# A change to a kernel

A Trainium2 kernel in raw Bass. Each change is traced through the code before it is run; then its result is given, and at the end why.

## The inputs

From the reference program:

~~~python
kernel_name = 'mk_seq_postln_d1_jaxref_r8_83b021'
~~~

The reference program's inputs, by name, type and shape:

~~~text
L0_attn_embeddings: float32 [8, 512, 128]
L0_attn_W_Q: float32 [128, 128]
L0_attn_W_K: float32 [128, 128]
L0_attn_W_V: float32 [128, 128]
L0_ffn_gate_w: float32 [128, 8]
L0_ffn_gate_b: float32 [8]
L0_ffn_w1: float32 [8, 128, 512]
L0_ffn_b1: float32 [8, 512]
L0_ffn_w2: float32 [8, 512, 128]
L0_ffn_b2: float32 [8, 128]
L0_ffn_ln_g: float32 [128]
L0_ffn_ln_b: float32 [128]
~~~

## The kernel

This version passes the check below. Parts that the changes do not touch are left out, as marked.

~~~python
from contextlib import ExitStack
import concourse.bass as bass
from concourse import mybir
F32 = mybir.dt.float32
F16 = mybir.dt.float16
BF16 = mybir.dt.bfloat16
I32 = mybir.dt.int32
U32 = mybir.dt.uint32
U8 = mybir.dt.uint8
ALU = mybir.AluOpType
ACT = mybir.ActivationFunctionType
AX = mybir.AxisListType
P = 128
FIRST = 4
UNROLL = 8
LAG = 4
W1_LAG = 3
AHEAD = 3
W1_AHEAD = 2
TEMPERATURE = 0.9
EPS = 1e-5
BSCALE = 64.0
MASKED = -1e30
RSQRT_MAGIC = float(0x5F3759DF)
def moe_block(nc, emb, W_Q, W_K, W_V, gate_w, gate_b, w1, b1, w2, b2, ln_g, ln_b, out):
    B, S, D = emb.shape
    E, _, F = w1.shape
    TB = S // P
    NT = B * TB
    N = NT * P
    FC = F // P
    TOPK = 2
    SCALE = float(D) ** -0.5
    assert D == P and TB == 4 and E == 8
    HALF = TB // 2
    PARTS = (4 * 2, 6 * 2, 7 * 2, 7 * 2 + 1, 8 * 2)
    NP = len(PARTS)
    REGION = N + P
    SLOTS = REGION * E + (E - 1) * P
    J = N * TOPK // P + E - 1
    FULL = FIRST * TB * TOPK - (E - 1)
    WHOLE = [b * HALF * TOPK + E - 1 for b in PARTS]
    REST = J - FULL
    BODIES = -(-J // UNROLL)
    LAST = J - (BODIES - 1) * UNROLL
    BOUND = FULL // UNROLL
    PADS_IN = BOUND - 1
    BLOCKS = 2 * E - 1
    ROW = D + 2
    GATE, BACK = D, D + 1
    slots = nc.dram_tensor("slots", [SLOTS, ROW], F32, kind="Internal").ap()
    returned = nc.dram_tensor("returned", [TOPK * N + BLOCKS * P, D], F32, kind="Internal").ap()
    ctx = ExitStack()
    with ctx:
        def sb(name, shape, dt=F32):
            return ctx.enter_context(nc.sbuf_tensor(name, shape, dt))
        def sem(name):
            return ctx.enter_context(nc.semaphore(name))
# ... lines 59 to 62 left out
        before = sb("before", [P, P], F16)
# ... lines 64 to 77 left out
        OFF = [P * i * (i + 1) // 2 for i in range(TB + 1)]
# ... lines 79 to 100 left out
        both = sb("both", [P, 2, TB + 1, E], F16)
# ... lines 102 to 119 left out
        pad_at = sb("pad_at", [1, E], I32)
        expert_of = sb("expert_of", [1, LAG + J + 2], I32)
        row_of = sb("row_of", [1, J], I32)
        empty = sb("empty", [P, BLOCKS, ROW])
# ... lines 124 to 126 left out
        LO = 32
# ... lines 128 to 132 left out
        RING = 4
# ... lines 134 to 139 left out
        Y_RING = 16
        y = x[:, 0:Y_RING, :]
        EARLY = 4 * TB
# ... lines 143 to 147 left out
        bank = [ctx.enter_context(nc.psum_tensor(f"bank{i}", [P, 512], F32)) for i in range(8)]
# ... lines 149 to 152 left out
        def psT(s):
            return ps_of_step[(s - AHEAD) % 4][:, 0:P]
        def psT_of(j, s):
            return A0[:, j * P:(j + 1) * P] if isinstance(j, int) and j < AHEAD else psT(s)
        def psY(s):
            return ps_of_step[(s + LAG) % 4][:, P:P + D]
        prefix_psum = A1[:, P:P + (TB + 1) * E]
        const_ready = sem("const_ready")
# ... lines 161 to 179 left out
        gap_ready, egap_ready = sem("gap_ready"), sem("egap_ready")
        both_ready = sem("both_ready")
        route_psum, route_read = sem("route_psum"), sem("route_read")
        dispatch_ready, numbers_ready = sem("dispatch_ready"), sem("numbers_ready")
        pads_known = sem("pads_known")
        dispatched = [sem(f"dispatched{g}") for g in range(2)]
        padded_out = sem("padded_out")
        emptied = sem("emptied")
        bias_loaded, bias_ready = sem("bias_loaded"), sem("bias_ready")
        b1_psum, b1_ready = sem("b1_psum"), sem("b1_ready")
        slot_loaded = [sem(f"slot_loaded{s}") for s in range(UNROLL)]
        slot_read = sem("slot_read")
        wait_held = sem("wait_held")
        w1_ready = sem("w1_ready")
        w1_loaded = [sem(f"w1_loaded{s}") for s in range(UNROLL)]
        first_psum, step_done = sem("first_psum"), sem("step_done")
        slotT_ready, h_ready, y_ready = sem("slotT_ready"), sem("h_ready"), sem("y_ready")
        y_returned = [sem(f"y_returned{s}") for s in range(Y_RING)]
        pair_loaded = [sem(f"pair_loaded{b}") for b in range(B + 1)]
        normed, res_ready = sem("normed"), sem("res_ready")
        aggregated, rooted, scaled = sem("aggregated"), sem("rooted"), sem("scaled")
        late_ready = {b: sem(f"late_ready{b}") for b in (4, 5, 6, 7, 8)}
        stored = sem("stored")
        NCONST, FIRST_CONST = 13 + B, 4
        UNITS = 3
        UNIT = [(0, 1), (2,), (3,)]
        block = ctx.enter_context(nc.Block())
        def xn(t):
            return rows[:, 0, t, 0:D]
        def returns_to(end):
            return [16 * len(range(s, end, Y_RING)) for s in range(Y_RING)]
        LOAD_AT = {b: WHOLE[0] + 15 + b for b in range(4)} | {b: WHOLE[1] + 10 + b for b in (4, 5)}
        LN_B_AT = WHOLE[0] - 3
        FINAL_AT, FINAL_SHARE = WHOLE[0] + 7, 6
        NORM_FROM, NORM_AT, OUT_AT, ROOT_AT = 2 * TB, 55, 67, (52, 65)
        LAST_ACT = HALF // 2
        LAST_TILES = NT - HALF
        ROOTS = ((0, 4 * TB), (0, 6 * TB), (4 * TB, 6 * TB), (6 * TB, 7 * TB), (6 * TB, 7 * TB),
                 (7 * TB, LAST_TILES), (7 * TB, LAST_TILES), (LAST_TILES, NT), (LAST_TILES, NT))
        def root_tiles(r):
            return slice(*ROOTS[r])
        def tiles_of(b):
            return range(LAST_TILES, NT) if b == B else range(b * TB, LAST_TILES if b == B - 1 else (b + 1) * TB)
        @block.sync
        def _(sp):
            emb_t = emb.rearrange("b (t p) d -> b p t d", p=P)
            def load_x(b):
                sp.dma_start(x[:, b * TB:(b + 1) * TB, :], emb_t[b]).then_inc(x_loaded[b], 16)
            def copy_rows(b):
                tiles = slice(b * TB, (b + 1) * TB)
                sp.wait_ge(xn_ready, b + 1)
                sp.dma_start(rows[:, 1, tiles, 0:D], rows[:, 0, tiles, 0:D]).then_inc(rows_copied[b], 16)
            def fill_pads(e, at):
                sp.dma_start(slots[bass.ds(at, P), :], empty[:, e, :]).then_inc(padded_out, 16)
            def pad_rows():
                sp.wait_ge(pads_known, 1)
                _, at = nc.values_load_multi_w_load_instructions(
                    pad_at[0:1, :], engines=[mybir.EngineType.SP], min_val=0, max_val=SLOTS - P,
                    skip_runtime_bounds_check_because="a region has room for a tile behind its last row")
                return at
            def tile_rows(first, n):
                _, at = nc.values_load_multi_w_load_instructions(
                    row_of[0:1, bass.ds(first, n)], engines=[mybir.EngineType.SP], min_val=0, max_val=SLOTS - P,
                    skip_runtime_bounds_check_because="table_link() computes a tile's first row")
                return at
            def tile_experts(first, n):
                _, e = nc.values_load_multi_w_load_instructions(
                    expert_of[0:1, bass.ds(LAG + first, n)], engines=[mybir.EngineType.SP], min_val=0, max_val=E - 1,
                    skip_runtime_bounds_check_because="table_link() computes 0 .. E - 1")
                return e
            def load_w1(j, e):
                sp.wait_ge(step_done, j - UNROLL + 1)
                sp.dma_start(w1_now[:, j % UNROLL, :], w1[bass.ds(e, 1)].rearrange("a p f -> (a p) f")).then_inc(w1_loaded[j % UNROLL], 16)
            def load_slots(s, at):
                sp.dma_start(slot_x[:, s, :], slots[bass.ds(at, P), :]).then_inc(slot_loaded[s], 16)
            def load_pair(b):
                tiles, batch = tiles_of(b), min(b, B - 1)
                for k in range(TOPK):
                    back = returned[k * N + batch * S:k * N + (batch + 1) * S, :].rearrange("(p t) d -> p t d", p=P)
                    sp.dma_start(pair[:, k, tiles.start:tiles.stop, :],
                                 back[:, tiles.start - batch * TB:tiles.stop - batch * TB, :]).then_inc(pair_loaded[b], 16)
            def wait_whole(n):
                for r, done in enumerate(returns_to(WHOLE[n])):
                    sp.wait_ge(y_returned[r], done)
# ... lines 264 to 285 left out
            sp.wait_ge(numbers_ready, 1)
            first_rows = tile_rows(0, AHEAD + 1)
            sp.wait_ge(dispatched[0], 16 * TOPK * FIRST * TB)
            for s, at in enumerate(first_rows):
                load_slots(s, at)
            copy_rows(B - 3)
            for s, at in enumerate(tile_rows(AHEAD + 1, UNROLL - AHEAD - 1), AHEAD + 1):
                if s == AHEAD + 1:
                    sp.wait_ge(pT_ready, (B - 1) * UNITS + 1)
                elif s == AHEAD + 2:
                    sp.wait_ge(pT_ready, B * UNITS)
                elif s == AHEAD + 3:
                    copy_rows(B - 2)
                load_slots(s, at)
            def body(i):
                tiles = LAST if isinstance(i, int) and i == BODIES - 1 else UNROLL
                at = tile_rows(i * UNROLL, tiles)
                late = isinstance(i, int) and i >= BOUND
                first_w1 = max(i * UNROLL - W1_LAG, BOUND * UNROLL) if late else 0
                experts = tile_experts(first_w1, i * UNROLL + tiles - W1_LAG - first_w1) if late else []
                for s in range(tiles):
                    j = i * UNROLL + s
                    sp.wait_ge(slot_read, j - (UNROLL - 1))
                    sp.sem_inc(wait_held, 1)
                    if isinstance(i, int) and j == FULL:
                        sp.wait_ge(dispatched[1], 16 * TOPK * (B - FIRST) * TB)
                        sp.wait_ge(padded_out, 16 * E)
                        sp.wait_ge(emptied, 16)
                    load_slots(s, at[s])
                    if i == PADS_IN and s == tiles // 2 - 1:
                        pads = pad_rows()
                    if i == PADS_IN and s >= tiles // 2:
                        for e in (2 * s - tiles, 2 * s - tiles + 1):
                            fill_pads(e, pads[e])
                    if j == UNROLL + AHEAD + 2:
                        copy_rows(B - 1)
                    if late and j - W1_LAG >= BOUND * UNROLL:
                        load_w1(j - W1_LAG, experts[j - W1_LAG - first_w1])
                    for b, at_j in LOAD_AT.items():
                        if isinstance(i, int) and j == at_j:
                            if b in (0, FIRST):
                                wait_whole(0 if b < FIRST else 1)
                            load_pair(b)
            for i in range(1, BOUND):
# ... lines 330 to 350 left out
        def _(pe):
            def transpose_x(b):
                pe.wait_ge(x_loaded[b], 16)
                if b:
                    pe.wait_ge(v_ready, b)
                for t in range(TB):
                    m = nc.tensor.transpose(A0[:, t * P:(t + 1) * P], x[:, b * TB + t, :], ident[:])
                m.then_inc(xT_psum, 1)
            def project_g(b):
                pe.wait_ge(xT_ready, b + 1)
                nc.tensor.matmul(A0[:], mqk[:], xT[:], start=True, stop=True).then_inc(g_psum, 1)
            def project_v(b):
                pe.wait_ge(g_ready, b + 1)
                for t in range(TB):
                    m = nc.tensor.matmul(A0[:, t * P:(t + 1) * P], xT[:, t * P:(t + 1) * P], wv[:], start=True, stop=True)
                m.then_inc(v_psum, 1)
            def scores(b):
                pe.wait_ge(g_ready, b + 1)
                if b:
                    pe.wait_ge(probs_ready, b * UNITS)
                for u in range(UNITS):
                    for i in UNIT[u]:
                        nc.tensor.matmul(score[i], gT[:, i * P:(i + 1) * P], xT[:, 0:(i + 1) * P], start=True, stop=False)
                        m = nc.tensor.matmul(score[i][:, i * P:(i + 1) * P], ident_b[:], mask[:], start=False, stop=True)
                    m.then_inc(scores_psum, 1)
# ... lines 376 to 401 left out
            def transpose_xn(b):
                pe.wait_ge(xn_ready, b + 1)
                if b:
                    pe.wait_ge(logits_read, b)
                    pe.wait_ge(route_read, b)
                else:
                    pe.wait_ge(b1_ready, 1)
                for t in range(TB):
                    m = nc.tensor.transpose(A1[:, t * P:(t + 1) * P], xn(b * TB + t), ident[:])
                m.then_inc(xnT_psum, 1)
            def gate(b):
                pe.wait_ge(xnT_ready, b + 1)
                if b == 0:
                    pe.wait_ge(gate_loaded, 32)
                for t in range(TB):
                    m = nc.tensor.matmul(A1[:, t * E:(t + 1) * E], xnT[:, t * P:(t + 1) * P], gw[:], start=True, stop=True)
                m.then_inc(logits_psum, 1)
            def prefix_sums(b):
                pe.wait_ge(both_ready, b + 1)
                where = prefix_psum
                nc.tensor.matmul(where, before[:], both[:, b % 2, :, :].rearrange("p t e -> p (t e)"), start=True, stop=False)
                for t in range(TB):
                    m = nc.tensor.matmul(where[:, (t + 1) * E:].rearrange("p (t e) -> p t e", e=E), ones_h[:],
                                         both[:, b % 2, t:t + 1, :].broadcast_to([P, TB - t, E]),
                                         start=False, stop=(t == TB - 1))
                m.then_inc(route_psum, 1)
            def transpose_slots(i, s):
                pe.wait_ge(slot_loaded[s], i * 16 + 16)
                if not isinstance(i, int) or i * UNROLL + s - AHEAD >= LAG + 4:
                    pe.wait_ge(y_ready, i * UNROLL + (s - AHEAD - LAG - 3))
                return nc.tensor.transpose(psT_of(i if not isinstance(i, int) else i * UNROLL + s, s), slot_x[:, s, 0:D], ident[:])
            def step(b):
                transpose_x(b + 1)
                transpose_probs(b, 0)
                transpose_probs(b, 1)
                project_g(b + 1)
                if b == 2:
                    prefix_sums(0)
                weigh_values(b, 0)
                transpose_probs(b, 2)
                if b > 2:
                    prefix_sums(b - 2)
                scores(b + 1)
                weigh_values(b, 1)
                weigh_values(b, 2)
                if b:
                    transpose_xn(b - 1)
                project_v(b + 1)
                if b:
                    gate(b - 1)
            def last_step():
# ... lines 453 to 457 left out
                pe.wait_ge(v_ready, B)
                for s in range(AHEAD):
                    transpose_slots(0, s).then_inc(first_psum, 1)
                prefix_sums(b - 2)
                weigh_values(b, 1)
# ... lines 463 to 467 left out
                pe.wait_ge(attn_read, B)
                pe.wait_ge(slotT_ready, AHEAD)
                transpose_slots(0, AHEAD).then_inc(first_psum, 1)
                transpose_slots(0, AHEAD + 1).then_inc(first_psum, 1)
            def stay_awake(n):
                for _ in range(n):
                    nc.tensor.matmul(T0[:], idle[:, 0:P], idle[:], start=True, stop=True)
# ... lines 475 to 492 left out
            def one_hot(e):
                return by_expert[:].bitcast(U8)[:, bass.ds(e[1], 2 * P)].bitcast(F16)
            def expand(i, s, late):
                pe.wait_ge(slotT_ready, i * UNROLL + (s + 1))
                if late:
                    pe.wait_ge(w1_loaded[s], (i - BOUND) * 16 + 16)
                else:
                    pe.wait_ge(w1_ready, i * UNROLL + (s + 1))
                first = isinstance(i, int) and i == 0
                if not first or s > 2:
                    pe.wait_ge(h_ready, i * UNROLL + (s - 2))
                bank_ = psH_first[s] if first else psH[s % 4]
                for c in range(FC):
                    o, cols = bank_[:, c * P:(c + 1) * P], slice(c * P, (c + 1) * P)
                    m = nc.tensor.matmul(o, w1_now[:, s, cols], slot_xT[:, s % RING, :], start=True, stop=True)
                m.then_inc(step_done, 1)
            def contract(j, s, e):
                pe.wait_ge(h_ready, j + 1)
                if not isinstance(j, int) or j > 3:
                    pe.wait_ge(y_ready, j - 3)
                o = psY(s)
                nc.tensor.matmul(o, one_hot(e), bias[:], start=True, stop=False)
                for c in range(FC):
                    w2_c = w2_all[:].bitcast(U8)[:, 4 * c * D:][:, bass.ds(e[0], 4 * D)].bitcast(F32)
                    m = nc.tensor.matmul(o, h[:, s % RING, c * P:(c + 1) * P], w2_c, start=False, stop=(c == FC - 1))
                return m
            def expert_numbers(first, n):
                _, e = nc.values_load_multi_w_load_instructions(expert_of[0:1, bass.ds(first, n)],
                                                                engines=[mybir.EngineType.PE], min_val=0, max_val=E - 1,
                                                                skip_runtime_bounds_check_because="table_link() computes 0 .. E - 1")
                return [(pe.snap(k * (4 * FC * D)), pe.snap(k * (2 * P))) for k in e]
            FIRST_EXPANDED = 2
            def body(i, first=False, late=False, last=False):
                tiles = LAST if last else UNROLL
                e = expert_numbers(i * UNROLL, tiles + (1 if last else 0))
                for s in range(FIRST_EXPANDED if first else 0, tiles):
                    if s + AHEAD < tiles:
                        transpose_slots(i, s + AHEAD)
                    elif not last:
                        transpose_slots(i + 1, s + AHEAD - UNROLL)
                    if not first or s >= LAG:
                        contract(i * UNROLL + s - LAG, (s - LAG) % UNROLL, e[s])
                    if last and s == LAST - 1:
                        contract(J - LAG, (J - LAG) % UNROLL, e[s + 1]).then_inc(step_done, 1)
                    if not first and s == 3:
                        pe.wait_ge(route_read, B)
                    expand(i, s, late)
                    if first and s == 4:
                        prefix_sums(B - 2)
                    if first and s == 6:
                        transpose_xn(B - 1)
                    if first and s == 7:
                        gate(B - 1)
                    if isinstance(i, int) and (i, s) == (1, 1):
                        prefix_sums(B - 1)
            for b in range(B - 1):
                step(b)
            pe.wait_ge(ew_loaded, 16 * 2 * E)
            pe.wait_ge(const_ready, NCONST)
            pe.wait_ge(bias_ready, 5)
            pe.wait_ge(numbers_ready, 1)
            last_step()
            body(0, first=True)
            for i in range(1, BOUND):
                body(i)
            pe.wait_ge(numbers_ready, 2)
            with pe.Fori(BOUND, BODIES - 1) as i:
                body(i, late=True)
            body(BODIES - 1, late=True, last=True)
            e = expert_numbers(J, LAG)
            for s in range(1, LAG):
                contract(J - LAG + s, (J - LAG + s) % UNROLL, e[s]).then_inc(step_done, 1)
        @block.scalar
        def _(act):
            def copy_g(b):
                act.wait_ge(g_psum, b + 1)
                nc.scalar.activation(gT[:], A0[:], ACT.Copy).then_inc(g_ready, 1)
            def copy_v(b):
                act.wait_ge(v_psum, b + 1)
                nc.scalar.activation(v[:].rearrange("p t d -> p (t d)"), A0[:], ACT.Copy).then_inc(v_ready, 1)
            def copy_xnT(b):
                act.wait_ge(xnT_psum, b + 1)
                nc.scalar.activation(xnT[:], A1[:], ACT.Copy).then_inc(xnT_ready, 1)
            def copy_probsT(b, u):
                act.wait_ge(pT_psum, b * UNITS + (u + 1))
                a, n = OFF[UNIT[u][0]], OFF[UNIT[u][-1] + 1] - OFF[UNIT[u][0]]
                nc.scalar.activation(probsT[:, a:a + n], (T0, T1, T0)[u][:, 0:n], ACT.Copy).then_inc(pT_ready, 1)
            def normalise_x(b):
                act.wait_ge(rstd_ready, b + 1)
                for t in range(TB):
                    m = nc.scalar.activation(xn(b * TB + t), z[:, t, :], ACT.Identity, bias=shift[:, t:t + 1], scale=rstd[:, t:t + 1])
                m.then_inc(xn_ready, 1)
            def exponentials(b):
                for u in range(UNITS):
                    act.wait_ge(negmax_ready, b * UNITS + (u + 1))
                    for i in UNIT[u]:
                        col = slice(b * TB + i, b * TB + i + 1)
                        m = nc.scalar.activation(probs[:, OFF[i]:OFF[i + 1]], score[i], ACT.Exp,
                                                 bias=negmax[:, col], accum_out=rowsum[:, col])
                    m.then_inc(probs_ready, 1)
            def copy_xT(b):
                act.wait_ge(xT_psum, b + 1)
                nc.scalar.activation(xT[:], A0[:], ACT.Copy).then_inc(xT_ready, 1)
            def gate_tanh(b):
                tiles = slice(b * TB, (b + 1) * TB)
                act.wait_ge(gap_ready, b + 1)
                nc.scalar.activation(egap[:, tiles], gap[:, tiles], ACT.Tanh, scale=0.5 / TEMPERATURE).then_inc(egap_ready, 1)
            def step(b):
                copy_xT(b + 1)
                copy_probsT(b, 0)
                copy_probsT(b, 1)
                if b == 2:
                    gate_tanh(0)
                copy_g(b + 1)
                if b > 2:
                    gate_tanh(b - 2)
                copy_probsT(b, 2)
                if b:
                    normalise_x(b - 1)
                exponentials(b + 1)
                if b:
                    copy_xnT(b - 1)
                copy_v(b + 1)
            def last_step(e):
                b = B - 1
                copy_probsT(b, 0)
                copy_probsT(b, 1)
                take_w1(0, e[0])
                nc.scalar.activation(unused[:], ones[:, 0:1], ACT.Gelu)
                copy_probsT(b, 2)
                gate_tanh(b - 2)
                take_w1(1, e[1])
                normalise_x(b - 1)
                copy_xnT(b - 1)
            act.dma_start(x[:, 0:TB, :], emb[0].rearrange("(t p) d -> p t d", p=P)).then_inc(x_loaded[0], 16)
            act.wait_ge(ones_ready, 1)
            nc.scalar.activation(egap[:, 0:1], ones[:, 0:1], ACT.Exp)
            act.wait_ge(wT_psum, 1)
            nc.scalar.activation(wqkT[:], A1[:, 0:2 * P], ACT.Copy).then_inc(wT_ready, 1)
            copy_xT(0)
            act.wait_ge(m_psum, 1)
            nc.scalar.activation(mqk[:], A1[:, 2 * P:3 * P], ACT.Copy, scale=SCALE).then_inc(m_ready, 1)
            copy_g(0)
            copy_v(0)
            exponentials(0)
            for b in range(B - 1):
                step(b)
            def expert_numbers(first, n):
                _, e = nc.values_load_multi_w_load_instructions(expert_of[0:1, bass.ds(first, n)],
                                                                engines=[mybir.EngineType.Activation], min_val=0, max_val=E - 1,
                                                                skip_runtime_bounds_check_because="table_link() computes 0 .. E - 1")
                return e
            def take_w1(s, e):
                nc.scalar.activation(w1_now[:, s % UNROLL, :], w1_all[:, bass.ds(e, 1), :].rearrange("p a f -> p (a f)"),
                                     ACT.Copy).then_inc(w1_ready, 1)
            def gelu(j, s, first):
                act.wait_ge(step_done, j + 1 + (1 if isinstance(j, int) and j == J - 1 else 0))
                bank_ = psH_first[s] if isinstance(j, int) and j < UNROLL else psH[s % 4]
                for c in range(FC):
                    cols = slice(c * P, (c + 1) * P)
                    m = nc.scalar.activation(h[:, s % RING, cols], bank_[:, cols], ACT.Gelu,
                                             bias=b1_cols[:, c:][:, bass.ds(first, 1)])
                m.then_inc(h_ready, 1)
            def scale_and_shift(k):
                return nc.scalar.activation(pair[:, 1, k, :], pair[:, 0, k, :], ACT.Identity,
                                            bias=sum_shift[:, k:k + 1], scale=sum_rstd[:, k:k + 1])
            def normalise(t, done):
                scale_and_shift(t)
                scale_and_shift(t + 1).then_inc(done, 1)
            def take_root(r):
                act.wait_ge(aggregated, r + 1)
                tiles = root_tiles(r)
                nc.scalar.activation(sum_var[:, tiles].rearrange("p (t a) -> p t a", a=1), sum_moments[:, tiles, 1:2],
                                     ACT.Sqrt, bias=eps[:]).then_inc(rooted, 1)
            def normalise_late(b, r, done, n=TB):
                act.wait_ge(scaled, r + 1)
                for k in tiles_of(b)[0:n]:
                    m = scale_and_shift(k)
                m.then_inc(done, 1)
            def body(i, e=None, last=False):
                first = e is not None
                tiles = LAST if last else UNROLL
                late = isinstance(i, int) and i >= BOUND
                n = tiles + W1_AHEAD if not isinstance(i, int) or i < BOUND - 1 else tiles
                e = e or expert_numbers(i * UNROLL + LAG, n)
                for s in range(tiles):
                    if not late and s + W1_AHEAD < n:
                        take_w1(s + W1_AHEAD, e[s + W1_AHEAD])
                    gelu(i * UNROLL + s, s, act.snap(e[s] * FC))
                    if first and s == 3:
                        gate_tanh(B - 2)
                    if first and s == 4:
                        normalise_x(B - 1)
                    if first and s == 5:
                        copy_xnT(B - 1)
                    if (i, s) == (1, 1):
                        gate_tanh(B - 1)
                    if isinstance(i, int):
                        j = i * UNROLL + s
                        if j in ROOT_AT:
                            take_root(ROOT_AT.index(j))
                        if j in (NORM_AT, OUT_AT):
                            act.wait_ge(scaled, 1 if j == NORM_AT else 2)
                        t = NORM_FROM + 2 * (j - NORM_AT)
                        if NORM_FROM <= t < EARLY:
                            normalise(t, normed)
                        if j >= OUT_AT:
                            normalise(2 * (j - OUT_AT), res_ready)
            act.wait_ge(ew_loaded, 16 * 2 * E)
            act.wait_ge(b1_ready, 1)
            act.wait_ge(numbers_ready, 1)
            first_experts = expert_numbers(LAG, UNROLL + W1_AHEAD)
            last_step(first_experts)
            body(0, first_experts)
            for i in range(1, BODIES):
                if i == BOUND:
                    act.wait_ge(numbers_ready, 2)
                body(i, last=(i == BODIES - 1))
            take_root(2)
            for t in range(2 * (J - OUT_AT), EARLY, 2):
# ... lines 713 to 725 left out
        def _(dve):
            vec = nc.vector
            def maxima(b, u):
                dve.wait_ge(scores_psum, b * UNITS + (u + 1))
                for i in UNIT[u]:
                    m = vec.reduce_max(negmax[:, b * TB + i:b * TB + i + 1], score[i], AX.X, negate=True)
                m.then_inc(negmax_ready, 1)
            def residual(b):
                dve.wait_ge(attn_psum, b + 1)
                vec.reciprocal(rinv[:], rowsum[:, b * TB:(b + 1) * TB])
                dve.drain()
                if b:
                    dve.wait_ge(xn_ready, b)
                for t in range(TB):
                    m = vec.scalar_tensor_tensor(out=z[:, t, :], in0=O[:, t * P:(t + 1) * P], scalar=rinv[:, t:t + 1],
                                                 in1=x[:, b * TB + t, :], op0=ALU.mult, op1=ALU.add)
                m.then_inc(attn_read, 1)
            def rsqrt_step(i, r, variance, tmp):
# ... lines 744 to 753 left out
                elif i == 6:
                    vec.scalar_tensor_tensor(out=tmp, in0=tmp, scalar=-0.5 * 0.375 ** 3, in1=variance, op0=ALU.mult, op1=ALU.mult)
                else:
                    vec.scalar_tensor_tensor(out=r, in0=tmp, scalar=1.5 * 0.375, in1=r, op0=ALU.add, op1=ALU.mult)
            def add_ln_b(b):
                x1 = rows[:, 0, b * TB:(b + 1) * TB, 0:D]
                vec.tensor_tensor(x1, x1, lnb[:].rearrange("p (a d) -> p a d", a=1).broadcast_to([P, TB, D]), ALU.add)
            def copy_slots(j, s):
                if isinstance(j, int) and j < AHEAD:
                    dve.wait_ge(first_psum, AHEAD)
                elif isinstance(j, int) and j < AHEAD + 2:
                    dve.wait_ge(first_psum, j + 1)
                else:
                    dve.wait_ge(step_done, j - (AHEAD - 1))
                vec.tensor_copy(slot_back[:, bass.ds(j, 1)], slot_x[:, s % UNROLL, BACK:ROW])
                vec.tensor_copy(slot_gate[:, j % (2 * UNROLL):j % (2 * UNROLL) + 1], slot_x[:, s % UNROLL, GATE:BACK]).then_inc(slot_read, 1)
                vec.tensor_copy(slot_xT[:, s % RING, :], psT_of(j, s)).then_inc(slotT_ready, 1)
# ... lines 771 to 840 left out
            ROUTE_LINKS = 4
# ... lines 842 to 866 left out
            ONE_EXPERT = 65536.0
            REST_AT = {UNROLL + 3: (0, 1, 2, 3), UNROLL + 4: (4, 5), UNROLL + 5: (6, 7), UNROLL + 6: (8,),
                       UNROLL + 7: (9,), UNROLL + 8: (10, 11)}
            def tiles_by(n, m):
                return tile_start[:, 0:n].rearrange("p (t a) -> p t a", a=1).broadcast_to([1, n, m])
            def by_tiles(row, n, m):
                return row.rearrange("p (a e) -> p a e", a=1).broadcast_to([1, n, m])
            def split_found(first, n):
                vec.tensor_scalar(row_of[:, first:first + n], found[:, 0:n], 0xFFFF, None, ALU.bitwise_and)
                vec.tensor_scalar(expert_of[:, LAG + first:LAG + first + n], found[:, 0:n], 16, None,
                                  ALU.logical_shift_right).then_inc(numbers_ready, 1)
            def first_table(q):
# ... lines 879 to 894 left out
                elif q == 7:
                    vec.tensor_tensor(found[:, 0:FULL], steps[:, 0:FULL], tile_start[:, 0:FULL], ALU.add)
                else:
                    split_found(0, FULL)
            def rest_table(q):
# ... lines 900 to 931 left out
                elif q == 10:
                    vec.scalar_tensor_tensor(out=found[:], in0=steps[:], scalar=part_at[:, 0:1], in1=tile_start[:],
                                             op0=ALU.add, op1=ALU.add)
                else:
                    split_found(FULL, REST)
            def step(b):
                if b == B - 1:
                    for s in range(AHEAD):
                        copy_slots(s, s)
                for u in range(UNITS):
                    if b < B - 1:
                        maxima(b + 1, u)
                    if b > 2:
                        dve.drain()
                        route_link(b - 2, u)
                if b > 2:
                    dve.drain()
                    route_link(b - 2, UNITS)
                residual(b)
                if b == 1:
                    norm_and_choose(1, norm=False)
                norm_and_choose(b, choose=b > 1, route=0 if b == 1 else None, table=b - 2 == FIRST - 1,
                                slots=(AHEAD, AHEAD + 1, AHEAD + 2) if b == B - 1 else None)
            def split_biases():
                dve.wait_ge(bias_loaded, 32)
                low = slice(LO, LO + E)
                vec.tensor_scalar(bias_f[low, :], bias_f[low, :], BSCALE, None, ALU.mult).then_inc(bias_ready, 1)
                vec.tensor_scalar(bias[0:E, :], bias_f[0:E, :], BSCALE, None, ALU.mult).then_inc(bias_ready, 1)
                dve.wait_ge(bias_ready, 2)
                vec.tensor_copy(bias_t[low, :], bias_f[low, :]).then_inc(bias_ready, 1)
                dve.wait_ge(bias_ready, 3)
                vec.tensor_tensor(bias[low, :], bias_f[low, :], bias_t[low, :], ALU.subtract).then_inc(bias_ready, 2)
# ... lines 964 to 968 left out
            vec.memset(eps[:], EPS)
            vec.memset(ones[:], 1.0).then_inc(ones_ready, 1)
            dve.wait_ge(ones_ready, 1)
            for u in range(UNITS):
                maxima(0, u)
            dve.wait_ge(const_ready, NCONST)
            split_biases()
            dve.wait_ge(b1_psum, 1)
            vec.tensor_copy(b1_cols[:], A1[:, 0:E * FC]).then_inc(b1_ready, 1)
            step(0)
            dve.wait_ge(gate_loaded, 32)
            for b in range(1, B):
                step(b)
            def weigh(i, s):
                j = i * UNROLL + s
                dve.wait_ge(step_done, j + LAG + (0 if j == J - LAG else 1))
                if j >= Y_RING:
                    dve.wait_ge(y_returned[j % Y_RING], 16 * (j // Y_RING))
                vec.tensor_scalar(y[:, j % Y_RING, :], psY(s), slot_gate[:, j % (2 * UNROLL):j % (2 * UNROLL) + 1], None, ALU.mult).then_inc(y_ready, 1)
            one = "p (t a) -> p t a"
            def over(row, n):
                return row[:].rearrange("p (a d) -> p a d", a=1).broadcast_to([P, n, D])
            def minus_mean_times_rstd(tiles):
                return vec.scalar_tensor_tensor(out=sum_shift[:, tiles].rearrange(one, a=1), in0=sum_moments[:, tiles, 0:1],
                                                scalar=-1.0, in1=sum_rstd[:, tiles].rearrange(one, a=1),
                                                op0=ALU.mult, op1=ALU.mult)
            def add_pair(b):
                tiles = slice(tiles_of(b).start, tiles_of(b).stop)
                dve.wait_ge(pair_loaded[b], 16 * TOPK)
                vec.tensor_tensor(pair[:, 0, tiles, :], pair[:, 0, tiles, :], pair[:, 1, tiles, :], ALU.add)
            def take_stats(b):
                for t in tiles_of(b):
                    vec.bn_stats(sum_stats[:, t, :], pair[:, 0, t, :])
            def aggregate(b):
                for t in tiles_of(b):
                    m = vec.bn_aggr(sum_moments[:, t, :], sum_stats[:, t, :])
                return m
            def times_g(b):
                z_ = pair[:, 1, b * TB:(b + 1) * TB, :]
                vec.tensor_tensor(z_, z_, over(lng, TB), ALU.mult)
            def plus_x(b):
                tiles = slice(b * TB, (b + 1) * TB)
                vec.tensor_tensor(pair[:, 0, tiles, :], pair[:, 1, tiles, :], rows[:, 0, tiles, 0:D], ALU.add)
            def finish_root(r, shifted=True):
                tiles = root_tiles(r)
                dve.wait_ge(rooted, r + 1)
                m = vec.reciprocal(sum_rstd[:, tiles], sum_var[:, tiles])
                if shifted:
                    dve.drain()
                    m = minus_mean_times_rstd(tiles)
                m.then_inc(scaled, 1)
            def centre_times_g(b):
                for t in tiles_of(b):
                    vec.scalar_tensor_tensor(out=pair[:, 1, t, :], in0=pair[:, 0, t, :], scalar=sum_moments[:, t, 0:1],
                                             in1=lng[:], op0=ALU.subtract, op1=ALU.mult)
            def times_rstd_plus_x(b):
                for t in tiles_of(b):
                    vec.scalar_tensor_tensor(out=pair[:, 0, t, :], in0=pair[:, 1, t, :], scalar=sum_rstd[:, t:t + 1],
                                             in1=rows[:, 0, t, 0:D], op0=ALU.mult, op1=ALU.add)
            def scale_first(b):
                dve.wait_ge(normed, (b - 1) * TB // 2)
                times_g(b)
            HEAD = [("add", 3), ("stats", 4), ("aggregate", 2)]
            FUSED = [("centre", 5), ("rescale", 5), ("stats", 4), ("aggregate", 2)]
            PLAIN = [("scale", 3), ("plus", 3), ("stats", 4), ("aggregate", 2)]
            FINAL = [(what, b, cost) for b in range(4) for what, cost in HEAD]
# ... lines 1035 to 1040 left out
            def finished_by(j):
                share, n = FINAL_SHARE * (j - FINAL_AT), 0
                while n < len(FINAL) and sum(cost for _, _, cost in FINAL[:n + 1]) <= share:
                    n += 1
                return n
            def final_unit(q):
                what, b, _ = FINAL[q]
# ... lines 1048 to 1063 left out
                elif what == "plus":
                    plus_x(b)
                else:
                    finish_root(b)
            def take_moments(b):
                dve.drain()
                take_stats(b)
                dve.drain()
                aggregate(b).then_inc(aggregated, 1)
# ... lines 1073 to 1085 left out
                    take_moments(b)
                    finish_root(2 * b - 10)
                    centre_times_g(b)
                    finish_root(2 * b - 9)
                    dve.drain()
                    times_rstd_plus_x(b)
                    take_moments(b)
                finish_root(8)
                dve.drain()
                for t in tiles_of(8)[LAST_ACT:]:
                    m = vec.tensor_scalar(pair[:, 1, t, :], pair[:, 0, t, :], sum_rstd[:, t:t + 1], sum_shift[:, t:t + 1],
                                          ALU.mult, ALU.add)
                m.then_inc(late_ready[8], 1)
            def body(i, first=False, last=False):
                for s in range(LAST if last else UNROLL):
                    if (not last or s + AHEAD < LAST) and not (first and s < AHEAD):
                        copy_slots(i * UNROLL + s + AHEAD, s + AHEAD)
                    if s >= LAG:
                        weigh(i, s - LAG)
                    elif not first:
                        weigh(i - 1, s - LAG + UNROLL)
                    if first and s == 7:
                        norm_and_choose(B, norm=False)
                    if i == 1 and s in (1, 2):
                        for q in (2 * s - 2, 2 * s - 1):
                            dve.drain()
                            route_link(B - 1, q)
                    if i * UNROLL + s in REST_AT:
                        for q in REST_AT[i * UNROLL + s]:
                            dve.drain()
                            rest_table(q)
                    j = i * UNROLL + s
                    if j == LN_B_AT:
                        dve.wait_ge(small_loaded, 32)
                        dve.wait_ge(dispatched[0], 16 * TOPK * FIRST * TB)
                        dve.wait_ge(dispatched[1], 16 * TOPK * (B - FIRST) * TB)
                    if LN_B_AT <= j < LN_B_AT + B:
                        add_ln_b(j - LN_B_AT)
                    if j >= FINAL_AT:
                        for q in range(finished_by(j), finished_by(j + 1)):
                            final_unit(q)
# ... lines 1127 to 1130 left out
            for i in range(1, BODIES):
                body(i, last=(i == BODIES - 1))
            for j in range(J - LAG, J):
                weigh(j // UNROLL, j % UNROLL)
            last_steps()
        @block.gpsimd
        def _(pool):
            made = sem("made")
            g_ = nc.gpsimd
            g_.memset(ident[:], 0.0).then_inc(made, 1)
            g_.memset(mask[:], 0.0).then_inc(made, 1)
            pool.wait_ge(made, 2)
            g_.affine_select(out=ident[:], in_=ident[:], compare_op=ALU.not_equal, fill=1.0, base=0,
                             pattern=[[-1, P]], channel_multiplier=1).then_inc(const_ready, 1)
            g_.affine_select(out=mask[:], in_=mask[:], compare_op=ALU.is_ge, fill=MASKED, base=0,
                             pattern=[[-1, P]], channel_multiplier=1).then_inc(const_ready, 1)
            g_.memset(before[:], 1.0).then_inc(const_ready, 1)
            pool.wait_ge(const_ready, 3)
            g_.tensor_copy(ident_b[:], ident[:]).then_inc(const_ready, 1)
            g_.affine_select(out=before[:], in_=before[:], compare_op=ALU.is_gt, fill=0.0, base=0,
                             pattern=[[1, P]], channel_multiplier=-1).then_inc(const_ready, 1)
            g_.memset(ones_h[:], 1.0).then_inc(const_ready, 1)
            small = dict(channel_multiplier=0, allow_small_or_imprecise_dtypes=True)
            g_.iota(expert_id[:], [[1, E]], base=0, **small).then_inc(const_ready, 1)
            g_.iota(tile_start[:], [[P, REST]], base=0, **small).then_inc(const_ready, 1)
            g_.iota(first_place[:], [[REGION, E]], base=0, **small).then_inc(const_ready, 1)
            for b in range(B):
                g_.iota(rows[:, :, b * TB:(b + 1) * TB, BACK], [[N, TOPK], [1, TB]], base=b * S, channel_multiplier=TB,
                        allow_small_or_imprecise_dtypes=True).then_inc(const_ready, 1)
            g_.memset(expert_of[:], 0).then_inc(const_ready, 1)
            g_.memset(bias[:], 0.0).then_inc(const_ready, 1)
            g_.memset(empty[:], 0.0).then_inc(made, 1)
            g_.memset(by_expert[:], 0.0).then_inc(made, 1)
            pool.wait_ge(made, 4)
            g_.iota(empty[:, :, BACK], [[P, BLOCKS]], base=TOPK * N, channel_multiplier=1,
                    allow_small_or_imprecise_dtypes=True).then_inc(const_ready, 1)
            hot = by_expert[:].rearrange("p (e m) -> p e m", e=E)
            g_.affine_select(out=hot, in_=hot, compare_op=ALU.not_equal, fill=1.0 / BSCALE, base=0,
                             pattern=[[-1, E], [0, P]], channel_multiplier=1).then_inc(made, 1)
            pool.wait_ge(made, 5)
            g_.affine_select(out=hot, in_=hot, compare_op=ALU.not_equal, fill=1.0 / BSCALE, base=-LO,
                             pattern=[[-1, E], [0, P]], channel_multiplier=1).then_inc(const_ready, 1)
            RETURNS_AHEAD = 3
            def dispatch(b, t):
                for k in range(TOPK):
                    c = k * TB + t
                    g_.indirect_dma_start(slots, bass.IndirectOffsetOnAxis(ap=slot_of[:, b, c:c + 1], axis=0),
                                          rows[:, k, b * TB + t, :], None).then_inc(dispatched[0 if b < FIRST else 1], 16)
            def give_back(j):
                pool.wait_ge(y_ready, j + 1)
                g_.indirect_dma_start(returned, bass.IndirectOffsetOnAxis(ap=slot_back[:, j:j + 1], axis=0),
                                      y[:, j % Y_RING, :], None).then_inc(y_returned[j % Y_RING], 16)
            for b in range(B):
                if b == B - 1:
                    for j in range(RETURNS_AHEAD):
                        give_back(j)
                pool.wait_ge(dispatch_ready, b + 1)
                pool.wait_ge(rows_copied[b], 16)
                for t in range(TB):
                    dispatch(b, t)
            for j in range(RETURNS_AHEAD, J):
                give_back(j)
_INS = ["L0_attn_embeddings", "L0_attn_W_Q", "L0_attn_W_K", "L0_attn_W_V", "L0_ffn_gate_w", "L0_ffn_gate_b",
        "L0_ffn_w1", "L0_ffn_b1", "L0_ffn_w2", "L0_ffn_b2", "L0_ffn_ln_g", "L0_ffn_ln_b"]
def kernel(**inputs):
# ... lines 1196 to 1201 left out
    for name in _INS:
        a = _np.ascontiguousarray(inputs[name])
        arrays[f"in_{name}_dram"] = a
        args.append(nc.dram_tensor(f"in_{name}_dram", a.shape, _mybir.dt.from_np(a.dtype), kind="ExternalInput").ap())
    shape = arrays["in_L0_attn_embeddings_dram"].shape
    args.append(nc.dram_tensor("out_0_dram", shape, _mybir.dt.float32, kind="ExternalOutput").ap())
    moe_block(nc, *args)
    r = _run(nc, [arrays], core_ids=[0])
    return r.results[0]["out_0_dram"]
~~~

## The check

Each version is built for the chip and then run in the instruction-level simulator with its race detector on. The run must end, and the outputs must be finite and agree with the reference within bounds. A version can fail by a data race, a semaphore race, a deadlock, NaN or inf, wrong values, a read of memory that it has not written, or a refusal by the build. The simulator fills memory that was never written with NaN and refuses most reads of bytes that still belong to an earlier tile. The race detector takes semaphore waits and drains, with what follows from them, as order. Queue order serves between TensorE's matmuls and transposes, except in the row-tile case below; on another engine it does not order a compute instruction's write after an earlier compute instruction's read, whatever the distance. It also counts as data races, when nothing orders them, two engines on one PSUM bank and 32-partition quadrant, reads included; two matmuls from different row tiles of one tiling mode into one bank and quadrant; and two Pool instructions in which different Q7 cores both read or both write the same 16 partitions, the cores being counted from each operand's start partition. A wait on an engine's compute instruction covers its earlier compute instructions. Most reads of SBUF or PSUM bytes last written under another tensor's name are refused, padding included.

## Change 1, to the kernel above

~~~diff
--- before.py
+++ after.py
@@ -192,7 +192,7 @@
         wait_held = sem("wait_held")
         w1_ready = sem("w1_ready")
         w1_loaded = [sem(f"w1_loaded{s}") for s in range(UNROLL)]
-        first_psum, step_done = sem("first_psum"), sem("step_done")
+        first_psum, step_done, contracted = sem("first_psum"), sem("step_done"), sem("contracted")
         slotT_ready, h_ready, y_ready = sem("slotT_ready"), sem("h_ready"), sem("y_ready")
         y_returned = [sem(f"y_returned{s}") for s in range(Y_RING)]
         pair_loaded = [sem(f"pair_loaded{b}") for b in range(B + 1)]
@@ -515,7 +515,7 @@
                 for c in range(FC):
                     w2_c = w2_all[:].bitcast(U8)[:, 4 * c * D:][:, bass.ds(e[0], 4 * D)].bitcast(F32)
                     m = nc.tensor.matmul(o, h[:, s % RING, c * P:(c + 1) * P], w2_c, start=False, stop=(c == FC - 1))
-                return m
+                m.then_inc(contracted, 1)
             def expert_numbers(first, n):
                 _, e = nc.values_load_multi_w_load_instructions(expert_of[0:1, bass.ds(first, n)],
                                                                 engines=[mybir.EngineType.PE], min_val=0, max_val=E - 1,
@@ -533,7 +533,7 @@
                     if not first or s >= LAG:
                         contract(i * UNROLL + s - LAG, (s - LAG) % UNROLL, e[s])
                     if last and s == LAST - 1:
-                        contract(J - LAG, (J - LAG) % UNROLL, e[s + 1]).then_inc(step_done, 1)
+                        contract(J - LAG, (J - LAG) % UNROLL, e[s + 1])
                     if not first and s == 3:
                         pe.wait_ge(route_read, B)
                     expand(i, s, late)
@@ -561,7 +561,7 @@
             body(BODIES - 1, late=True, last=True)
             e = expert_numbers(J, LAG)
             for s in range(1, LAG):
-                contract(J - LAG + s, (J - LAG + s) % UNROLL, e[s]).then_inc(step_done, 1)
+                contract(J - LAG + s, (J - LAG + s) % UNROLL, e[s])
         @block.scalar
         def _(act):
             def copy_g(b):
@@ -646,7 +646,7 @@
                 nc.scalar.activation(w1_now[:, s % UNROLL, :], w1_all[:, bass.ds(e, 1), :].rearrange("p a f -> p (a f)"),
                                      ACT.Copy).then_inc(w1_ready, 1)
             def gelu(j, s, first):
-                act.wait_ge(step_done, j + 1 + (1 if isinstance(j, int) and j == J - 1 else 0))
+                act.wait_ge(step_done, j + 1)
                 bank_ = psH_first[s] if isinstance(j, int) and j < UNROLL else psH[s % 4]
                 for c in range(FC):
                     cols = slice(c * P, (c + 1) * P)
@@ -981,7 +981,7 @@
                 step(b)
             def weigh(i, s):
                 j = i * UNROLL + s
-                dve.wait_ge(step_done, j + LAG + (0 if j == J - LAG else 1))
+                dve.wait_ge(contracted, j + 1)
                 if j >= Y_RING:
                     dve.wait_ge(y_returned[j % Y_RING], 16 * (j // Y_RING))
                 vec.tensor_scalar(y[:, j % Y_RING, :], psY(s), slot_gate[:, j % (2 * UNROLL):j % (2 * UNROLL) + 1], None, ALU.mult).then_inc(y_ready, 1)
@@ -1098,12 +1098,12 @@
                 m.then_inc(late_ready[8], 1)
             def body(i, first=False, last=False):
                 for s in range(LAST if last else UNROLL):
-                    if (not last or s + AHEAD < LAST) and not (first and s < AHEAD):
-                        copy_slots(i * UNROLL + s + AHEAD, s + AHEAD)
                     if s >= LAG:
                         weigh(i, s - LAG)
                     elif not first:
                         weigh(i - 1, s - LAG + UNROLL)
+                    if (not last or s + AHEAD < LAST) and not (first and s < AHEAD):
+                        copy_slots(i * UNROLL + s + AHEAD, s + AHEAD)
                     if first and s == 7:
                         norm_and_choose(B, norm=False)
                     if i == 1 and s in (1, 2):
~~~

### Trace

1. The hunks, in order.
 - A new semaphore `contracted` is created.
 - `contract` no longer returns `m`; it ends with `m.then_inc(contracted, 1)`.
 - `contract(J - LAG, ...)` in the last PE body loses its `step_done` increment.
 - The three tail contracts lose theirs.
 - `gelu` waits `step_done >= j + 1` for every j.
 - `weigh` waits `contracted >= j + 1`.
 - In the DVE `body`, `weigh` now precedes `copy_slots`. This touches `ps_of_step` banks (psT columns 0:P, psY columns P:P+D), `slot_gate`, `y_ready`, `slotT_ready`.

2. Constants: `late_ready` ends at 8 and `tiles_of(B)` is used as 8, so B=8, NT=32, J=64+7=71. FULL=32-7=25, BOUND=3, BODIES=9, LAST=7. The last body covers j=64..70.

3. Do the counts still agree? `expand` increments `step_done` once per tile, 71 in all. `gelu(70)` waits 71, and `expand(70)` supplies it. `contracted` gets one increment per contract, in tile order, from PE alone; the Trainium skill's TensorE page states that matmuls complete in program order. `weigh(j)` waiting j+1 therefore means contract(j) is done. No caller shown still uses the return value. Counts close.

4. Does the DVE reorder deadlock? At tile j, DVE does weigh(j-4) and then copy_slots(j+3). Contract(j-4) sits at PE step j, behind expand(j-1), which needs `slotT_ready >= j`, that is copy_slots(j-1), done four DVE trips earlier. The transpose of slot j+3 needs `y_ready >= j-7`, given by weigh(j-8). At j=67: weigh(63) needs contract(63), issued at PE step 67, which needs nothing later. No cycle.

5. Is `slot_gate` written before weigh reads it? Contract(j) waits `h_ready >= j+1`; gelu(j) follows expand(j), which waited `slotT_ready >= j+1`, the increment behind copy_slots(j)'s gate copy. The 16-deep ring also holds: copy_slots(jj) waits `step_done >= jj-2`, behind contract(jj-7), which waited `y_ready >= jj-10`, past weigh(jj-16). Closed.

6. Is psY safe now that weigh(j-4) may run beside expand(j)? psY is in ps_of_step bank j%4; expand writes `psH[s % 4]` or `psH_first[s]`. Those bank lists are left out, so no finding is drawn from them. The next shown writer of bank j%4 is the transpose of slot j+7, with `y_ready >= j-3`, which is weigh(j-4). Closed for psY.

7. Is psT safe? Before the change, copy_slots(j+3) stood ahead of weigh(j-4), so `y_ready >= j-3` covered both readers of bank j%4. Now that value covers only weigh(j-4). In a middle trip, j=20: slot 23 lies in bank 0, and PE's next writes to that bank come at step 24. Expand(23) at step 23 has already waited `slotT_ready >= 24`, posted by copy_slots(23). The ordinary trips close through that wait.

8. Last body: does the same wait stand ahead of every contract? At `s == LAST - 1`, PE step 70, the order is contract(66), contract(67), then `expand(i, s, late)` for 70. Contract(67) is pulled one step early, ahead of expand(70)'s `slotT_ready >= 71`. Its bank: psY(3) is `ps_of_step[(3+4)%4]`, bank 3. Slot 70 has s=6, so psT(6) is `ps_of_step[(6-3)%4]`, also bank 3.

9. What orders copy_slots(70) before contract(67)? DVE runs it at j=67, after weigh(63) and before weigh(64). Contract(67) waits `h_ready >= 68`, meaning gelu(67), which needs only `step_done >= 68`; and `y_ready >= 64`, whose 64th increment is weigh(63), now in front of the copy. The latest `slotT_ready` wait passed on PE is expand(69)'s 70, covering copy_slots(69). Contract(66) asks only `h_ready >= 67` and `y_ready >= 63`. The last transposes were at step 67, and no later `slot_loaded` wait remains on PE. Nothing orders DVE's read of bank 3, columns 0:P, against PE's write of bank 3, columns P:P+D, all four quadrants. The PSUM page counts disjoint columns of one bank and quadrant as a collision.

10. The tail: contract(68) waits `y_ready >= 65`, weigh(64), which follows copy_slots(70), and it stands behind expand(70). It closes; the fault is confined to contract(67).

11. Weighing: counts, progress and gate data hold. The moved copy_slots lost its cover through `y_ready`, and in the last body the early contract(67) is not behind the replacement cover. The order is missing on every schedule, so the detector should report a PSUM bank conflict between the slot-70 copy and contract(67).

Verdict before the run: it fails with a data race (chance of passing: 5 in 100).

### Result

The version failed with a data race.

~~~text
PsumBankConflict: PSUM bank conflict (core 0): PE WRITE(bank6) and the earlier DVE READ(bank6) both use PSUM bank 6, partitions 0-31, and nothing orders them: the earlier instruction is DVE instruction #829 and engine PE is only synchronized with DVE instructions through #826.
Prior Instruction I-7220 : DVE TensorCopy out=[dt.float32@slot_xT_set+256:[[512, 128], [1, 128]]] in=[dt.float32@bank6_set:[[512, 128], [1, 128]]]  update:S[slotT_ready]++1
Current Instruction I-3150 :  PE Matmult out=[dt.float32@bank6_set+128:[[512, 128], [1, 128]]] in=[dt.float16@bias_set:[[128, 128], [1, 128]], dt.float16@by_expert_set:R[PE_tmp_3148][[1024, 128], [1, 128]]] start_tensor_calc=True stop_tensor_calc=False tile_size=(128, 128) tile_position=(0, 0) 
~~~

## Trying a fix

Step 9 of the trace found this fault: DVE #829 is the slot-70 copy (slot_xT+256 is ring place 2), I-3150 is contract(67)'s bias matmul, both on bank6. Synchronization through #826 stops at weigh(63). The early contract needs slotT_ready >= J in front of it.

~~~diff
--- before.py
+++ after.py
@@ -534,4 +534,5 @@
                         contract(i * UNROLL + s - LAG, (s - LAG) % UNROLL, e[s])
                     if last and s == LAST - 1:
+                        pe.wait_ge(slotT_ready, J)
                         contract(J - LAG, (J - LAG) % UNROLL, e[s + 1])
                     if not first and s == 3:
~~~

The 71st slotT_ready increment is the slot-70 copy itself, so contract(67) now follows that read. No cycle arises: the copy follows weigh(63), which contract(67) already awaited, and asks only step_done >= 68, from expand(67). Other contracts stand behind an expand that has waited for the copy from their bank. Counts do not change. What remains is a left-out waiter on the former step_done total or a later hidden conflict. Chance of passing: 92 in 100.

The patched version passed the check.

The run confirms the cure under the check; the patched version was not run on a chip. The added wait puts `contract(67)` behind the slot-70 copy. All that goes is their overlap, which the bank rule forbids, and `weigh` stays ahead of `copy_slots`. The link of #826 to `weigh(63)` is inferred from instruction order, and taking `expand(67)` as the 68th `step_done` increment counts left-out lines for tiles 0 and 1. No other printed contract lacks this order.

## Why change 1 failed

The deciding rule, stated by the Trainium skill's PSUM page, is that two engines on one bank and quadrant need an order, even at disjoint columns. In the starting kernel `copy_slots(70)` stood ahead of `weigh(63)` on DVE, so the `y_ready >= 64` wait in `contract(67)` covered the psT read too. A chip can be harmed: colliding reads return wrong data. Whether the two accesses overlap in time on a chip was not tested.

The trace in hindsight. The forecast was right. Step 9 decided it, with step 8's bank arithmetic. Step 6 holds for psY in ordinary trips: weigh(j-4) reads what contract(j-4) wrote at PE step j, and the next shown write to that bank is the transpose of slot j+7 at step j+4, whose `y_ready >= j-3` is weigh(j-4). Its naming of that writer is false from j=64 on, where no slot j+7 exists: the next shown writer is then contract(j), whose own `y_ready >= j-3` gives the same order, so psY stays safe. Step 3's total of 71 expands rests partly on left-out lines, since `FIRST_EXPANDED = 2` leaves tiles 0 and 1 to them. Step 6's open doubt about the `psH` banks is settled by the run: the patched version still lets weigh(j-4) run beside expand(j) on the `contracted` wait, and the check reported no conflict.

To carry over. When two accesses on one engine swap places, a wait on the semaphore posted by the one that now comes first no longer covers the other. Recheck every wait on that semaphore, including in iterations where the other engine's order differs, such as an early contract in a last body.
